# A change to a kernel

A Trainium2 kernel in raw Bass. Each change is traced through the code before it is run; then its result is given, and at the end why.

## The inputs

From the reference program:

~~~python
kernel_name = 'mk_xattn_ffn_d1_seqx_r8_1e18ba'
~~~

The reference program's inputs, by name, type and shape:

~~~text
x: float32 [4, 512, 128]
ctx_768: float32 [4, 77, 96]
L0_xattn_Wq: float32 [128, 128]
L0_xattn_bq: float32 [128]
L0_xattn_Wkv: float32 [256, 96]
L0_xattn_bkv: float32 [256]
L0_xattn_Wo: float32 [128, 128]
L0_xattn_bo: float32 [128]
L0_ffn_gate_w: float32 [8, 128]
L0_ffn_wg: float32 [8, 512, 128]
L0_ffn_wu: float32 [8, 512, 128]
L0_ffn_wd: float32 [8, 128, 512]
~~~

## The kernel

This version passes the check below. Parts that the changes do not touch are left out, as marked.

~~~python
from contextlib import ExitStack
import concourse.bass as bass
from concourse import mybir
ALU = mybir.AluOpType
ACT = mybir.ActivationFunctionType
F32 = mybir.dt.float32
F32R = mybir.dt.float32r
BF16 = mybir.dt.bfloat16
U32 = mybir.dt.uint32
X = mybir.AxisListType.X
P = 128
B, L, D = 4, 512, 128
LT = L // P
NT = B * LT
M, C = 77, 96
H, DH = 16, 8
G = 4
QD = H // G
E, I, TOPK = 8, 512, 2
IC = I // P
# ... lines 21 to 23 left out
SPAN = B * L + P
TILES = B * L * TOPK // P + E - 1
DUMMY = TILES - B * L * TOPK // P
ROWW = D + 2
RET = B * L * TOPK
LAST = TILES - 1
# ... lines 30 to 37 stand in the diff
    with ExitStack() as ctx:
        def sb(name, shape, dt=F32):
            return ctx.enter_context(nc.sbuf_tensor(name, shape, dt))
        def sem(name):
            return ctx.enter_context(nc.semaphore(name))
        xb = sb("xb", [P, B, LT, D])
# ... lines 44 to 50 left out
        bo_s = sb("bo_s", [P, D])
        gateT_s = sb("gateT_s", [D, E])
        wgu_s = sb("wgu_s", [D, STAGED, 2 * I])
# ... lines 54 to 60 stand in the diff
        ones = sb("ones", [P, P], BF16)
        negpow = sb("negpow", [P, LT])
        low_rows = sb("low_rows", [P, G])
# ... lines 64 to 72 left out
        qt = sb("qt", [P, 2, L])
        qhi = sb("qhi", [P, L], F32R)
        qlo = sb("qlo", [P, L], F32R)
# ... lines 76 to 82 stand in the diff
        nmT = sb("nmT", [2 * H, 2, L], F32R)
        ER = 4
        ex = sb("ex", [M, ER, 2, L])
        osb = sb("osb", [P, 2, L])
        stack_in = osb[:].rearrange("p a (i r) -> p a i r", r=P)
# ... lines 88 to 94 stand in the diff
        rstd2 = sb("rstd2", [P, LT])
        xs = sb("xs", [P, NT, TOPK, ROWW])
        xn = xs[:, :, 0, 0:D].rearrange("p (b t) d -> p b t d", b=B)
        yb = xs[:].rearrange("p t k w -> p (t k w)")[:, 0:NT * TOPK * D].rearrange("p (t k d) -> p t k d", k=TOPK, d=D)
# ... lines 99 to 105 left out
        gap = sb("gap", [P, LT])
        gexp = sb("gexp", [P, LT])
        gden = sb("gden", [P, LT])
        head = sb("head", [P, E])
# ... lines 110 to 113 left out
        base = sb("base", [P, E])
        steps128 = sb("steps128", [1, NT])
        tile_no = sb("tile_no", [1, TILES])
# ... lines 117 to 144 stand in the diff
        s_dve = sem("s_dve")
        s_stat1 = sem("s_stat1"); s_rstd1 = sem("s_rstd1"); s_xn = sem("s_xn"); s_xb = sem("s_xb")
        s_kps = sem("s_kps"); s_kr = sem("s_kr"); s_ksr = sem("s_ksr"); s_kz = sem("s_kz")
        s_ks = sem("s_ks"); s_ks2 = sem("s_ks2")
# ... lines 149 to 151 left out
        s_l = sem("s_l"); s_mx = sem("s_mx"); s_nt = sem("s_nt"); s_nmp = sem("s_nmp"); s_nm = sem("s_nm")
        s_nmd = [sem(f"s_nmd{n}") for n in range(2)]
        s_s = sem("s_s"); s_e = sem("s_e"); s_pv = sem("s_pv"); s_osb = sem("s_osb")
        s_ot = sem("s_ot"); s_an = sem("s_an"); s_at = sem("s_at"); s_anT = sem("s_anT")
        s_wo = sem("s_wo"); s_x2 = sem("s_x2"); s_stat2 = sem("s_stat2"); s_rstd2 = sem("s_rstd2")
# ... lines 157 to 174 stand in the diff
                    [("R", b, lt, i) for lt in range(LT) for i in range(QD)] + [("T", b)])
# ... lines 176 to 182 stand in the diff
        queue = []
        for n in range(B * PAIRS + 1):
# ... lines 185 to 198 left out
            if n in (2, 5):
                steps.append(("N", 2 + n // 4))
            if n in split_at:
# ... lines 202 to 228 stand in the diff
            for t in range(STOP, LAST + 3):
                step(t, t)
        def at_least(eng, s, value):
            if not isinstance(value, int) or value > 0:
                eng.wait_ge(s, value)
        block = ctx.enter_context(nc.Block())
        @block.sync
        def _(sp):
# ... lines 237 to 247 left out
            for b in range(B):
# ... lines 249 to 252 left out
                if b == 0:
# ... lines 254 to 256 left out
                    sp.dma_start(xg[E * SPAN:E * SPAN + P * DUMMY, :].rearrange("(n p) w -> p n w", p=P),
                                 padrow[:, None, :].to_broadcast([P, DUMMY, ROWW])).then_inc(s_padw, 16)
                if b == 1:
# ... lines 260 to 271 stand in the diff
                at_least(sp, s_t, t - 1)
# ... lines 273 to 292 stand in the diff
            pool.memset(ident[:], 0.0).then_inc(s_pool, 1)
            pool.memset(before[:], 1.0).then_inc(s_pool, 1)
# ... lines 295 to 337 left out
            pool.iota(steps128[:], [[P, NT]], base=0, channel_multiplier=0,
                      allow_small_or_imprecise_dtypes=True).then_inc(s_cst, 1)
# ... lines 340 to 345 stand in the diff
                    rstd_1(b)
# ... lines 347 to 351 left out
            def rstd_2(b):
                pool.wait_ge(s_stat2, b + 1)
                if b:
                    pool.wait_ge(s_xs, b)
                pool.tensor_tensor(rstd2[:], ve2[:], negpow[:], ALU.pow).then_inc(s_rstd2, 1)
# ... lines 357 to 384 stand in the diff
            pe.wait_ge(s_id, 1)
# ... lines 386 to 399 stand in the diff
                    nc.tensor.matmul(st[:, i, 0:B * M], wk_s[:, i, :], ctxT_s[:], start=True, stop=True).then_inc(s_kps, 1)
                elif kind == "VP":
                    pe.wait_ge(s_wvo, 16 * 5)
                    for n in range(B):
                        last = nc.tensor.matmul(opv[0:M, D * n:D * n + D], ctxT_s[:, M * n:M * n + M], wv_s[:], start=True, stop=True)
# ... lines 405 to 420 left out
                elif kind == "R":
                    lt, i = s[2], s[3]
                    pe.wait_ge(s_qs, QD * b + i + 1)
# ... lines 424 to 431 stand in the diff
                        last = nc.tensor.transpose(w[0:2 * H, P * t:P * t + P],
                                                   nmp[:, b % 2, t].bitcast(F32).rearrange("p a h -> p (a h)"), ident[:])
                    last.then_inc(s_nt, 1)
                elif kind == "S":
                    n = PAIRS * b + s[2]
                    i = s[2] // 2
                    pe.wait_ge(s_nmd[b % 2], 32 * (b // 2 + 1))
# ... lines 439 to 445 stand in the diff
                    i = s[2] // 2
# ... lines 447 to 450 left out
                    for g in range(2 * (n % 2), 2 * (n % 2) + 2):
                        last = nc.tensor.matmul(opv[32 * g:32 * g + 32, :], vp[:, b, i // 2, i % 2, g, :],
# ... lines 453 to 482 left out
                elif kind == "K":
# ... lines 484 to 490 left out
                    for t in range(LT):
# ... lines 492 to 542 stand in the diff
            def high_part(e):
                act.wait_ge(s_wgu[e], 16)
# ... lines 545 to 555 stand in the diff
                act.dma_start(dst[:], src).then_inc(s_wq, 16)
# ... lines 557 to 559 left out
            nc.scalar.copy(stack_s[:], stack_in).then_inc(s_stack, 1)
# ... lines 561 to 567 stand in the diff
                    nc.scalar.copy(kr[:, i, :], st[:, i, 0:B * M]).then_inc(s_kr, 1)
                elif kind == "KB":
                    i = s[1]
                    act.wait_ge(s_kz, i + 1)
# ... lines 572 to 578 stand in the diff
                    for hf in range(2):
                        for j in range(2):
                            last = nc.scalar.copy(vp[:, :, hf, j, :, 16 * j:16 * j + DH],
                                                  opv[0:M, :].rearrange("m (b q g d) -> m b q g d", b=B, q=QD, g=G)[:, :, 2 * hf + j])
# ... lines 583 to 588 stand in the diff
                        act.wait_ge(s_pq, b - 1)
                    nc.scalar.copy(xnT[:, b % 2, :], w[:]).then_inc(s_xnT, 1)
# ... lines 591 to 625 left out
                elif kind == "Y":
                    act.wait_ge(s_x2t, b + 1)
# ... lines 628 to 657 stand in the diff
            chain = [0]
            def link(ins):
                chain[0] += 1
                ins.then_inc(s_dve, 1)
                dve.wait_ge(s_dve, chain[0])
            V = nc.vector
# ... lines 664 to 672 left out
            def norm1(b):
                dve.wait_ge(s_stat1, b + 1)
                dve.wait_ge(s_rstd1, b + 1)
                for t in range(LT):
                    ins = V.tensor_scalar(xn[:, b, t, :], xb[:, b, t, :], mv1[:, b, t, 0:1], rstd1[:, b, t:t + 1],
                                          ALU.subtract, ALU.mult)
                ins.then_inc(s_xn, 1)
# ... lines 680 to 685 stand in the diff
                V.memset(ks[:, i].rearrange("p b g m -> p (b g m)").bitcast(F32), 0.0).then_inc(s_kz, 1)
# ... lines 687 to 699 stand in the diff
                    if i == 0:
# ... lines 701 to 703 left out
                elif kind == "KB":
                    i = s[1]
                    dve.wait_ge(s_kz, i + 1)
# ... lines 707 to 713 stand in the diff
                elif kind == "R":
# ... lines 715 to 724 left out
                elif kind == "O":
# ... lines 726 to 731 left out
                    V.tensor_tensor(an[:, :, hf], o[:, :, :, 0:DH],
                                    rd[:, hf][:, :, :, None].to_broadcast([P, LT, 2 * G, DH]), ALU.mult).then_inc(s_an, 1)
# ... lines 734 to 743 stand in the diff
                    link(ins)
# ... lines 745 to 761 stand in the diff
                        ins = V.max(top[:, t, :], lg[:, t, :])
                    link(ins)
                    if b:
                        dve.wait_ge(s_gexp, b)
                    V.tensor_tensor(gap[:], top[:, :, 1], top[:, :, 0], ALU.subtract).then_inc(s_gap, 1)
                    for t in range(LT):
# ... lines 768 to 773 stand in the diff
                    link(ins)
                    V.tensor_tensor(chosen[:], pick[:, 0], pick[:, 1], ALU.add).then_inc(s_chosen, 1)
                    dve.wait_ge(s_gexp, b + 1)
                    link(V.tensor_scalar(gden[:], gexp[:], 1.0, None, ALU.add))
                    tb = slice(LT * b, LT * b + LT)
# ... lines 779 to 781 left out
                elif kind == "K":
# ... lines 783 to 787 left out
                    for k in range(TOPK):
                        ins = V.tensor_tensor(posk[:, k], pick[:, k], pos[:], ALU.mult)
                    link(ins)
                    for k in range(TOPK):
# ... lines 792 to 837 stand in the diff
    f = np.float32
# ... lines 839 to 848 left out
        for first in (ROW_HI, ROW_LO, ROW_KLO):
# ... lines 850 to 872 left out
    return dict(x=x, ctxT=ctxT, wq=np.ascontiguousarray(Wq.T), bq=np.ascontiguousarray(bq.reshape(D, 1)), stack=stack, wk=wk, wv=wv, wo=wo, bo=bo, gateT=gateT, wgu=wgu, wd=wdT, low=low)
# ... lines 874 to 883 left out
~~~

## The check

Each version is built for the chip and then run in the instruction-level simulator with its race detector on. The run must end, and the outputs must be finite and agree with the reference within bounds. A version can fail by a data race, a semaphore race, a deadlock, NaN or inf, wrong values, a read of memory that it has not written, or a refusal by the build. The simulator fills memory that was never written with NaN and refuses most reads of bytes that still belong to an earlier tile.

## Change 1, to the kernel above

~~~diff
--- before.py
+++ after.py
@@ -30,8 +30,13 @@
 BEFORE = 5
 STAGED = 4
 WARM = 24
-FILL = {"A": 8, "W": 6, "Y": 34, "G": 6, "K": 14}
-FILL_TILES = 16
+PHASE_AT = (0, 8, 16, TILES)
+PHASE_BATCHES = (2, 3, 4)
+for _n in range(2):
+    assert (PHASE_BATCHES[_n] * L * TOPK - E * (P - 1)) // P >= PHASE_AT[_n + 1]
+PHASE_MAX = max(b - a for a, b in zip(PHASE_AT, PHASE_AT[1:]))
+EULER = 2.718281828459045
+YR = 4
 def xattn_moe(nc, x, ctxT, wq, bq, stack, wk, wv, wo, bo, gateT, wgu, wd, low, out):
     xg = nc.dram_tensor("xg", (E * SPAN + DUMMY * P, ROWW), F32, kind="Internal").ap()
     yr = nc.dram_tensor("yr", (RET + P, D), F32, kind="Internal").ap()
@@ -54,7 +59,7 @@
         split = sb("split", [P, E, 2, 2 * I], F32R)
         whi, wlo = split[:, :, 0], split[:, :, 1]
         split_words = split[:].rearrange("p e n w -> p (e n w)")
-        KS, KS_AT = QD * B * G * M, E * 2 * 2 * I - QD * B * G * M
+        KS, KS_AT = QD * (B - 1) * G * M, E * 2 * 2 * I - QD * (B - 1) * G * M
         wd_s = sb("wd_s", [P, E, IC * D])
         ident = sb("ident", [P, P])
         before = sb("before", [P, P], BF16)
@@ -76,7 +81,10 @@
         Q_AT = 4
         qs = [split[:, Q_AT].rearrange("p n (i l) -> p (n i) l", l=L), sb("qs_odd", [P, QD, L], F32R)]
         kr = split_words[:, 0:QD * B * M].rearrange("p (n m) -> p n m", n=QD)
-        ks = split_words[:, KS_AT:KS_AT + KS].rearrange("p (i b g m) -> p i b g m", i=QD, b=B, g=G)
+        ks = split_words[:, KS_AT:KS_AT + KS].rearrange("p (i b g m) -> p i b g m", i=QD, b=B - 1, g=G)
+        ks_last = sb("ks_last", [P, QD, G, M], F32R)
+        def keys(b):
+            return ks[:, :, b] if b < B - 1 else ks_last[:]
         vp = sb("vp", [M, B, 2, 2, G, 32])
         nmx = sb("nmx", [P, 2, LT, G, QD])
         nmp = sb("nmp", [P, 2, LT, 2, G * QD], F32R)
@@ -88,7 +96,8 @@
         rd = sb("rd", [P, 2, LT, 2 * G])
         an = sb("an", [P, LT, 2, 2 * G, DH])
         anT = sb("anT", [D, L])
-        x2 = sb("x2", [P, B, LT, D])
+        x2_even = sb("x2_even", [P, 2, LT, D])
+        x2 = [x2_even[:, 0], xb[:, 1], x2_even[:, 1], xb[:, 3]]
         stat2 = sb("stat2", [P, LT, 6])
         mv2 = sb("mv2", [P, LT, 2])
         ve2 = sb("ve2", [P, LT])
@@ -117,28 +126,31 @@
         count = sb("count", [1, E])
         more = sb("more", [1, E, NT])
         ntile = sb("ntile", [1, E])
+        used = sb("used", [1, E + 1])
+        taken = sb("taken", [1, E + 1])
+        moved = sb("moved", [1, E])
+        euler = sb("euler", [P, LT])
         one8 = sb("one8", [1, E])
         tile_end = sb("tile_end", [1, E])
-        ended = sb("ended", [1, TILES, E])
+        ended = sb("ended", [1, PHASE_MAX, E])
         skip = sb("skip", [1, E])
-        skipped = sb("skipped", [1, TILES, E])
-        expf = sb("expf", [1, TILES])
-        blkf = sb("blkf", [1, TILES])
+        skipped = sb("skipped", [1, PHASE_MAX, E])
+        expf = sb("expf", [1, PHASE_MAX])
+        blkf = sb("blkf", [1, PHASE_MAX])
         tile_expert = sb("tile_expert", [1, TILES], U32)
         tile_block = sb("tile_block", [1, TILES], U32)
         pad_at = sb("pad_at", [1, E], U32)
         padrow = sb("padrow", [P, ROWW])
         warm = sb("warm", [P, 1])
         xt = xb[:, 0].rearrange("p t d -> p (t d)")[:, 0:2 * ROWW].rearrange("p (n w) -> p n w", n=2)
-        ysb = xb[:, 2, 0:2]
+        ysb = xb[:, 2, 0:YR]
         ehi, elo = qs[1][:, 0, 0:2 * P].rearrange("p (n m) -> p n m", n=2), qs[1][:, 1, 0:2 * P].rearrange("p (n m) -> p n m", n=2)
         meta = sb("meta", [P, TILES, 2])
         sg, hid, hT = qt, osb, xnT
-        ridx = sb("ridx", [P, 2], U32)
+        ridx = sb("ridx", [P, YR], U32)
         work = [ctx.enter_context(nc.psum_tensor(f"work{n}", [P, 512], F32)) for n in range(3)]
         opv = ctx.enter_context(nc.psum_tensor("opv", [P, 512], F32))
         st = ctx.enter_context(nc.psum_tensor("st", [P, G, 512], F32))
-        hT_bank = [opv, work[2]]
         s_x = [sem(f"s_xin{b}") for b in range(B)]
         s_wk = sem("s_wk"); s_wq = sem("s_wq"); s_wvo = sem("s_wvo"); s_wgu = [sem(f"s_wgu{e}") for e in range(E)]; s_wd = sem("s_wd")
         s_id = sem("s_id"); s_cst = sem("s_cst"); s_pool = sem("s_pool")
@@ -157,18 +169,19 @@
         s_xs = sem("s_xs"); s_x2t = sem("s_x2t"); s_x2T = sem("s_x2T")
         s_g = sem("s_g"); s_lg = sem("s_lg"); s_gap = sem("s_gap"); s_gexp = sem("s_gexp"); s_prob = sem("s_prob")
         s_chosen = sem("s_chosen"); s_rk = sem("s_rk"); s_pos = sem("s_pos"); s_row = sem("s_row")
-        s_disp = sem("s_disp"); s_out = sem("s_out")
+        s_disp = [sem(f"s_disp{b}") for b in range(B)]; s_out = sem("s_out")
         s_warm = sem("s_warm"); s_pad = sem("s_pad"); s_padw = sem("s_padw"); s_tab = sem("s_tab")
         s_ld = [sem(f"s_ld{n}") for n in range(2)]
         s_meta = sem("s_meta")
         s_t = sem("s_t"); s_eT = sem("s_eT"); s_elo = sem("s_elo"); s_whi = sem("s_whi"); s_wlo = sem("s_wlo"); s_wlo2 = sem("s_wlo2"); s_gate = sem("s_gate"); s_up = sem("s_up")
         s_silu = sem("s_silu"); s_hid = sem("s_hid"); s_h = sem("s_h"); s_hT = sem("s_hT")
         s_d = sem("s_d"); s_y = sem("s_y")
-        s_ret = [sem(f"s_ret{n}") for n in range(2)]
+        s_ret = [sem(f"s_ret{n}") for n in range(YR)]
+        s_ks3 = sem("s_ks3"); s_second = sem("s_second");
         s_yb = [sem(f"s_yb{n}") for n in range(B)]
         s_fin = sem("s_fin")
         PAIRS, EARLY = H // 2, 3
-        split_at = dict(zip((3, 6, 7, 9, B * PAIRS - 6), range(Q_AT + 1)))
+        split_at = dict(zip((3, 6, 7, 9, 25, 26, 27, 28), range(E)))
         ON_POOL = Q_AT
         def to_scores(b):
             rest = ([("Q", b, i) for i in range(QD)] +
@@ -176,7 +189,8 @@
             at = 12 if b else 21
             return rest[:at] + [("X", b + 1), ("P", b + 1)] * (b + 1 < B) + rest[at:]
         def from_values(b):
-            return [[("O", b, 0)], [("O", b, 1)], [("A", b)], [("W", b)], [], [("Y", b)], [("G", b)], [("K", b)]]
+            return [[("O", b, 0)], [("O", b, 1)], [("A", b)], [("W", b)], [], [("N2", b), ("Y", b)],
+                    [("G", b), ("G2", b)], [("K", b)]]
         steps = [("M", 0), ("KP", 0), ("N", 0), ("KP", 1), ("KP", 2), ("KP", 3), ("X", 0), ("KB", 0), ("P", 0), ("KB", 1), ("KB", 2), ("KB", 3)]
         first = to_scores(0)
         steps += first[:1] + [("M", 1)] + first[1:4] + [("N", 1)] + first[4:] + [("VP", 0)]
@@ -202,27 +216,38 @@
                 steps.append(("E", split_at[n]))
             if b and n < B * PAIRS:
                 steps += from_values(b - 1)[j]
-        for s in sum(from_values(B - 1), []):
-            steps += [("F", FILL.get(s[0], 0)), s]
-        late = [("E", e) for e in range(Q_AT + 1, E)]
+            if n == 2 * PAIRS + PAIRS - 1:
+                steps.append(("TB", 0))
+            if n == B * PAIRS - 1:
+                steps += [("O", B - 1, 0), ("L", -1), ("TB", 1)]
+        last = B - 1
+        for c, piece in enumerate(([("O", last, 1)], [("A", last)], [("W", last)], [("N2", last)], [("Y", last)], [("G", last)],
+                                   [("G2", last)], [("K", last)], [("TB", 2)])):
+            steps += [("L", c)] + piece
+        steps += [("L", c) for c in range(9, PHASE_AT[2] + 2)]
+        tail = {("O", last, 1), ("A", last), ("W", last), ("Y", last), ("G", last), ("K", last)}
         reader = {"X": (s_xnT, lambda b: b + 1), "P": (s_qt, lambda b: b + 1), "Q": (s_qs, lambda b, i: QD * b + i + 1),
                   "R": (s_mx, lambda b, lt, i: NT * b + QD * lt + i + 1), "T": (s_nm, lambda b: b + 1),
                   "O": (s_an, lambda b, h: 2 * b + h + 1), "A": (s_anT, lambda b: b + 1),
                   "W": (s_x2, lambda b: b + 1), "Y": (s_x2T, lambda b: b + 1),
                   "G": (s_lg, lambda b: b + 1), "K": (s_pos, lambda b: b + 1)}
         uses = [s for s in steps if s[0] in reader]
-        turn = {s: n for n, s in enumerate(uses)}
+        bank, earlier, held = {}, {}, [None, None, None]
+        for n, s in enumerate(uses):
+            bank[s] = 2 if s in tail else n % 3
+            earlier[s] = held[bank[s]]
+            held[bank[s]] = s
+        def read_out(eng, s):
+            if s:
+                who, value = reader[s[0]]
+                eng.wait_ge(who, value(*s[1:]))
+        free = [[s for s in uses if bank[s] == n][-1] for n in range(2)]
         def claim(eng, s):
-            n = turn[s]
-            if n >= 3:
-                who, value = reader[uses[n - 3][0]]
-                eng.wait_ge(who, value(*uses[n - 3][1:]))
-            return work[n % 3]
-        FIRST, STOP, UNROLL = 6, LAST, 4
-        assert (STOP - FIRST) % UNROLL == 0 and UNROLL % 2 == 0
+            read_out(eng, earlier[s])
+            return work[bank[s]]
+        FIRST, STOP, UNROLL = PHASE_AT[2] + 2, LAST, 4
+        assert (STOP - FIRST) % UNROLL == 0 and UNROLL % YR == 0
         def pipeline(eng, step):
-            for t in range(-1, FIRST):
-                step(t, t)
             with eng.Fori(0, (STOP - FIRST) // UNROLL) as i:
                 for c in range(UNROLL):
                     step(UNROLL * i + FIRST + c, FIRST + c)
@@ -260,12 +285,6 @@
                     for e in range(STAGED, E):
                         sp.wait_ge(s_wlo, e - STAGED + 1)
                         load_wgu(e)
-            sp.wait_ge(s_tab, 1)
-            for e in range(0, E, 2):
-                at = sp.value_load(pad_at[0:1, e:e + 1], min_val=e * SPAN, max_val=e * SPAN + B * L)
-                sp.dma_start(xg[bass.ds(at, P), :], padrow[:]).then_inc(s_padw, 16)
-            sp.wait_ge(s_padw, 16 * (E + 1))
-            sp.wait_ge(s_disp, 16 * NT * TOPK)
             blocks = xg.rearrange("(n p) w -> n p w", p=P)
             def load(t, c):
                 blk = sp.value_load(tile_block[0:1, bass.ds(t, 1)], min_val=0, max_val=E * SPAN // P + DUMMY - 1)
@@ -273,20 +292,38 @@
                 at_least(sp, s_meta, t - 1)
                 sp.dma_start(xt[:, c % 2, :],
                              blocks[bass.ds(blk, 1)].rearrange("a p w -> (a p) w")).then_inc(s_ld[c % 2], 16)
-            load(0, 0)
-            load(1, 1)
-            with sp.Fori(1, (TILES - 1) // 2) as i:
+            def pads():
+                sp.wait_ge(s_tab, 3)
+                for e in range(E):
+                    at = sp.value_load(pad_at[0:1, e:e + 1], min_val=e * SPAN, max_val=e * SPAN + B * L)
+                    sp.dma_start(xg[bass.ds(at, P), :], padrow[:]).then_inc(s_padw, 16)
+            for t in range(FIRST):
+                if t == PHASE_AT[0]:
+                    sp.wait_ge(s_tab, 1)
+                    sp.wait_ge(s_x2, 1)
+                    for b in range(PHASE_BATCHES[0]):
+                        sp.wait_ge(s_disp[b], 16 * LT * TOPK)
+                elif t == PHASE_AT[1]:
+                    sp.wait_ge(s_tab, 2)
+                    sp.wait_ge(s_disp[2], 16 * LT * TOPK)
+                elif t == PHASE_AT[2] - 3:
+                    pads()
+                elif t == PHASE_AT[2]:
+                    sp.wait_ge(s_disp[3], 16 * LT * TOPK)
+                    sp.wait_ge(s_padw, 16 * (E + 1))
+                load(t, t)
+            with sp.Fori(FIRST // 2, (TILES - 1) // 2) as i:
                 for c in range(2):
-                    load(2 * i + c, 2 + c)
+                    load(2 * i + c, FIRST + c)
             load(LAST, LAST)
-            for n in range(2):
-                sp.wait_ge(s_ret[n], 16 * ((TILES + 1 - n) // 2))
+            for n in range(YR):
+                sp.wait_ge(s_ret[n], 16 * ((TILES + YR - 1 - n) // YR))
             for b in range(B):
                 sp.dma_start(yb[:, LT * b:LT * b + LT].rearrange("p t k d -> p t (k d)"),
                              yr[TOPK * L * b:TOPK * L * (b + 1), :].rearrange("(t p k) d -> p t (k d)", p=P, k=TOPK)).then_inc(s_yb[b], 16)
             for b in range(B):
                 sp.wait_ge(s_fin, 2 * b + 2)
-                sp.dma_start(out[b].rearrange("(t p) d -> p t d", p=P), x2[:, b]).then_inc(s_out, 16)
+                sp.dma_start(out[b].rearrange("(t p) d -> p t d", p=P), x2[b]).then_inc(s_out, 16)
             sp.wait_ge(s_out, 16 * B)
         @block.gpsimd
         def _(pool):
@@ -340,6 +377,17 @@
             pool.iota(tile_no[:], [[1, TILES]], base=0, channel_multiplier=0,
                       allow_small_or_imprecise_dtypes=True).then_inc(s_cst, 1)
             pool.memset(one8[:], 1.0).then_inc(s_cst, 1)
+            pool.memset(euler[:], EULER).then_inc(s_pool, 1)
+            pool.memset(used[:], 0.0).then_inc(s_cst, 1)
+            pool.memset(taken[:], 0.0).then_inc(s_cst, 1)
+            pool.memset(ks_last[:].bitcast(F32), 0.0).then_inc(s_pool, 1)
+            done += 2
+            pool.wait_ge(s_pool, done)
+            pool.wait_ge(s_ksr, QD)
+            for g in range(G):
+                r = slice(32 * g, 32 * g + 32)
+                pool.tensor_copy(ks_last[r, :, g, :], kr[r, :, M * (B - 1):M * B].bitcast(F32)).then_inc(s_ks3, 1)
+                pool.wait_ge(s_ks3, g + 1)
             pool.wait_ge(s_wvo, 16 * 5)
             for b in range(B):
                 if b >= 2:
@@ -357,28 +405,52 @@
             def dispatch(b, n):
                 t, k = LT * b + n // TOPK, n % TOPK
                 pool.indirect_dma_start(out=xg, out_offset=bass.IndirectOffsetOnAxis(ap=row[:, t, k:k + 1], axis=0),
-                                        in_=xs[:, t, k, :], in_offset=None).then_inc(s_disp, 16)
-            for b in range(B):
-                if b < B - 1:
-                    rstd_2(b)
+                                        in_=xs[:, t, k, :], in_offset=None).then_inc(s_disp[b], 16)
+            def second(b):
+                tb = slice(LT * b, LT * b + LT)
                 pool.wait_ge(s_xs, b + 1)
-                pool.tensor_copy(xs[:, LT * b:LT * b + LT, 1, 0:D], xs[:, LT * b:LT * b + LT, 0, 0:D]).then_inc(s_pool, 1)
-                done += 1
-                pool.wait_ge(s_pool, done)
+                pool.tensor_copy(xs[:, tb, 1, 0:D], xs[:, tb, 0, 0:D]).then_inc(s_second, 1)
+            def rows_ready(b):
+                pool.wait_ge(s_second, b + 1)
                 pool.wait_ge(s_prob, b + 1)
                 pool.wait_ge(s_row, b + 1)
-                for n in range(LT * TOPK):
-                    if b == B - 2 and n == BEFORE:
-                        rstd_2(b + 1)
-                    dispatch(b, n)
             last_row = pool.to_reg(RET - 1)
             def step(t, c):
                 if c >= 2:
+                    slot = (c - 2) % YR
                     pool.wait_ge(s_y, t - 1)
                     pool.nop(nofuse=True)
-                    pool.indirect_dma_start(out=yr, out_offset=bass.IndirectOffsetOnAxis(ap=ridx[:, c % 2:c % 2 + 1], axis=0),
-                                            in_=ysb[:, c % 2, :], in_offset=None,
-                                            bounds_check=last_row, oob_is_err=False).then_inc(s_ret[c % 2], 16)
+                    pool.indirect_dma_start(out=yr, out_offset=bass.IndirectOffsetOnAxis(ap=ridx[:, slot:slot + 1], axis=0),
+                                            in_=ysb[:, slot, :], in_offset=None,
+                                            bounds_check=last_row, oob_is_err=False).then_inc(s_ret[slot], 16)
+            for b in range(B - 1):
+                if b < B - 2:
+                    rstd_2(b)
+                second(b)
+                rows_ready(b)
+                for n in range(LT * TOPK):
+                    if b == B - 3 and n == BEFORE:
+                        rstd_2(b + 1)
+                    if b == B - 2 and n == LT * TOPK - 1:
+                        step(2, 2)
+                    dispatch(b, n)
+            b = B - 1
+            rstd_2(b)
+            step(3, 3)
+            second(b)
+            step(4, 4)
+            step(5, 5)
+            pool.wait_ge(s_gap, B)
+            pool.tensor_tensor(gexp[:], euler[:], gap[:], ALU.pow).then_inc(s_gexp, 1)
+            step(6, 6)
+            step(7, 7)
+            rows_ready(b)
+            for n in range(LT * TOPK):
+                dispatch(b, n)
+                if n % 2:
+                    step(8 + n // 2, 8 + n // 2)
+            for t in range(8 + LT * TOPK // 2, FIRST):
+                step(t, t)
             pipeline(pool, step)
         @block.tensor
         def _(pe):
@@ -386,14 +458,64 @@
             def fill(count):
                 for n in range(count):
                     nc.tensor.transpose(st[:, 3, 0:P], ident[:], ident[:])
+            down_expert = [pe.alloc_register(f"down_expert{n}") for n in range(2)]
+            expert = {}
+            def step(t, c):
+                if c == -1:
+                    read_out(pe, free[0])
+                elif c == 0:
+                    pe.wait_ge(s_e, PAIRS * B)
+                    pe.wait_ge(s_wd, 16 * E)
+                    pe.wait_ge(s_wlo, ON_POOL)
+                    pe.wait_ge(s_wlo2, E - ON_POOL)
+                elif c == 1:
+                    pe.wait_ge(s_osb, 2 * B)
+                elif c == 2:
+                    read_out(pe, free[1])
+                if c in PHASE_AT[:-1]:
+                    pe.wait_ge(s_tab, PHASE_AT.index(c) + 1)
+                if 0 <= c <= LAST:
+                    e = pe.value_load(tile_expert[0:1, bass.ds(t, 1)], min_val=0, max_val=E - 1)
+                    expert[c] = e
+                    pe.wait_ge(s_elo, t + 1)
+                    for n, done in ((0, s_gate), (1, s_up)):
+                        whi_e, wlo_e = (w[:, bass.ds(e, 1), I * n:I * n + I].rearrange("p a n -> p (a n)") for w in (whi, wlo))
+                        nc.tensor.matmul(st[:, 2 * n + c % 2, :], ehi[:, c % 2, :], whi_e, start=True, stop=False)
+                        nc.tensor.matmul(st[:, 2 * n + c % 2, :], ehi[:, c % 2, :], wlo_e, start=False, stop=False)
+                        nc.tensor.matmul(st[:, 2 * n + c % 2, :], elo[:, c % 2, :], whi_e, start=False, stop=True).then_inc(done, 1)
+                if c + 1 <= LAST:
+                    pe.wait_ge(s_ld[(c + 1) % 2], 8 * (t + 1 - (c + 1) % 2) + 16)
+                    nc.tensor.transpose(work[0][:, 0:P], xt[:, (c + 1) % 2, 0:D], ident[:]).then_inc(s_t, 1)
+                if 1 <= c <= LAST + 1:
+                    pe.wait_ge(s_hid, t)
+                    at_least(pe, s_hT, t - 1)
+                    for n in range(IC):
+                        last = nc.tensor.transpose(opv[:, P * n:P * n + P], hid[:, (c + 1) % 2, P * n:P * n + P], ident[:])
+                    last.then_inc(s_h, 1)
+                if c >= 2:
+                    if isinstance(t, int) and STOP <= c < STOP + 2:
+                        down_e = pe.value_load(tile_expert[0:1, t - 2:t - 1], min_val=0, max_val=E - 1)
+                    elif not isinstance(t, int) and c < FIRST + 2:
+                        down_e = bass.RuntimeValue.of_register_unchecked(down_expert[c % 2], min_val=0, max_val=E - 1)
+                    else:
+                        down_e = expert[c - 2]
+                    pe.wait_ge(s_hT, t - 1)
+                    at_least(pe, s_y, t - 2)
+                    for n in range(IC):
+                        last = nc.tensor.matmul(work[1][:, 0:D], hT[:, c % 2, P * n:P * n + P],
+                                                wd_s[:, bass.ds(down_e, 1), D * n:D * n + D].rearrange("p a n -> p (a n)"),
+                                                start=(n == 0), stop=(n == IC - 1))
+                    last.then_inc(s_d, 1)
+                if c in (FIRST - 2, FIRST - 1, FIRST + UNROLL - 2, FIRST + UNROLL - 1):
+                    pe.reg_mov(down_expert[c % 2], e)
             fill(WARM)
             for s in steps:
                 kind = s[0]
                 b = s[1]
                 if kind in reader:
                     w = claim(pe, s)
-                if kind == "F":
-                    fill(s[1])
+                if kind == "L":
+                    step(b, b)
                 elif kind == "KP":
                     i = s[1]
                     pe.wait_ge(s_wk, 16 * 4)
@@ -424,8 +546,10 @@
                     if b == 0:
                         pe.wait_ge(s_ks, 2 * (i + 1))
                         pe.wait_ge(s_ks2, 2 * (i + 1))
+                    elif b == B - 1:
+                        pe.wait_ge(s_ks3, G)
                     nc.tensor.matmul(w[:, 0:G * M], qs[b % 2][:, i, P * lt:P * lt + P],
-                                     ks[:, i, b].rearrange("p g m -> p (g m)"), start=True, stop=True).then_inc(s_l, 1)
+                                     keys(b)[:, i].rearrange("p g m -> p (g m)"), start=True, stop=True).then_inc(s_l, 1)
                 elif kind == "T":
                     pe.wait_ge(s_nmp, b + 1)
                     for t in range(LT):
@@ -439,7 +563,7 @@
                     if n >= 2:
                         pe.wait_ge(s_e, n - 1)
                     for g in range(2 * (n % 2), 2 * (n % 2) + 2):
-                        last = nc.tensor.matmul(st[0:M, g, :], ks[:, i, b, g, :], qs[b % 2][:, i, :], start=True, stop=True)
+                        last = nc.tensor.matmul(st[0:M, g, :], keys(b)[:, i, g, :], qs[b % 2][:, i, :], start=True, stop=True)
                     last.then_inc(s_s, 1)
                 elif kind == "V":
                     n = PAIRS * b + s[2]
@@ -492,51 +616,6 @@
                         last = nc.tensor.matmul(w[:, LT * E:LT * E + E], ones[:], chosen[:, t, :],
                                                 start=(t == 0), stop=(t == LT - 1))
                     last.then_inc(s_rk, 1)
-            pe.wait_ge(s_e, PAIRS * B)
-            pe.wait_ge(s_osb, 2 * B)
-            pe.wait_ge(s_pos, B)
-            pe.wait_ge(s_wd, 16 * E)
-            pe.wait_ge(s_wlo, ON_POOL)
-            pe.wait_ge(s_wlo2, E - ON_POOL)
-            pe.wait_ge(s_tab, 1)
-            pe.wait_ge(s_padw, 16 * (E + 1))
-            fill(FILL_TILES)
-            down_expert = [pe.alloc_register(f"down_expert{n}") for n in range(2)]
-            expert = {}
-            def step(t, c):
-                if 0 <= c <= LAST:
-                    e = pe.value_load(tile_expert[0:1, bass.ds(t, 1)], min_val=0, max_val=E - 1)
-                    expert[c] = e
-                    pe.wait_ge(s_elo, t + 1)
-                    for n, done in ((0, s_gate), (1, s_up)):
-                        whi_e, wlo_e = (w[:, bass.ds(e, 1), I * n:I * n + I].rearrange("p a n -> p (a n)") for w in (whi, wlo))
-                        nc.tensor.matmul(st[:, 2 * n + c % 2, :], ehi[:, c % 2, :], whi_e, start=True, stop=False)
-                        nc.tensor.matmul(st[:, 2 * n + c % 2, :], ehi[:, c % 2, :], wlo_e, start=False, stop=False)
-                        nc.tensor.matmul(st[:, 2 * n + c % 2, :], elo[:, c % 2, :], whi_e, start=False, stop=True).then_inc(done, 1)
-                if c + 1 <= LAST:
-                    pe.wait_ge(s_ld[(c + 1) % 2], 8 * (t + 1 - (c + 1) % 2) + 16)
-                    nc.tensor.transpose(work[0][:, 0:P], xt[:, (c + 1) % 2, 0:D], ident[:]).then_inc(s_t, 1)
-                if 1 <= c <= LAST + 1:
-                    pe.wait_ge(s_hid, t)
-                    for n in range(IC):
-                        last = nc.tensor.transpose(hT_bank[(c + 1) % 2][:, P * n:P * n + P], hid[:, (c + 1) % 2, P * n:P * n + P], ident[:])
-                    last.then_inc(s_h, 1)
-                if c >= 2:
-                    if isinstance(t, int) and STOP <= c < STOP + 2:
-                        down_e = pe.value_load(tile_expert[0:1, t - 2:t - 1], min_val=0, max_val=E - 1)
-                    elif not isinstance(t, int) and c < FIRST + 2:
-                        down_e = bass.RuntimeValue.of_register_unchecked(down_expert[c % 2], min_val=0, max_val=E - 1)
-                    else:
-                        down_e = expert[c - 2]
-                    pe.wait_ge(s_hT, t - 1)
-                    at_least(pe, s_y, t - 2)
-                    for n in range(IC):
-                        last = nc.tensor.matmul(work[1][:, 0:D], hT[:, c % 2, P * n:P * n + P],
-                                                wd_s[:, bass.ds(down_e, 1), D * n:D * n + D].rearrange("p a n -> p (a n)"),
-                                                start=(n == 0), stop=(n == IC - 1))
-                    last.then_inc(s_d, 1)
-                if c in (FIRST - 2, FIRST - 1, FIRST + UNROLL - 2, FIRST + UNROLL - 1):
-                    pe.reg_mov(down_expert[c % 2], e)
             pipeline(pe, step)
         @block.scalar
         def _(act):
@@ -545,11 +624,28 @@
                 if e == 0:
                     act.wait_ge(s_ks, 2 * QD)
                     act.wait_ge(s_ks2, 2 * QD)
-                elif e == Q_AT:
+                    act.wait_ge(s_ks3, G)
+                elif e >= Q_AT:
                     act.wait_ge(s_s, PAIRS * (B - 1))
-                elif e > Q_AT:
+                nc.scalar.copy(whi[:, e], wgu_s[:, e % STAGED]).then_inc(s_whi, 1)
+            def step(t, c):
+                if c == -1:
                     act.wait_ge(s_s, PAIRS * B)
-                nc.scalar.copy(whi[:, e], wgu_s[:, e % STAGED]).then_inc(s_whi, 1)
+                if 0 <= c <= LAST:
+                    act.wait_ge(s_gate, t + 1)
+                    at_least(act, s_hid, t - 1)
+                    nc.scalar.activation(sg[:, c % 2, :], st[:, c % 2, :], ACT.Silu).then_inc(s_silu, 1)
+                if c + 1 <= LAST:
+                    act.wait_ge(s_t, t + 2)
+                    at_least(act, s_up, t)
+                    nc.scalar.copy(ehi[:, (c + 1) % 2, :], work[0][:, 0:P]).then_inc(s_eT, 1)
+                if c == -1:
+                    act.wait_ge(s_pad, 1)
+                    nc.scalar.activation(warm[:], padrow[:, 0:1], ACT.Silu).then_inc(s_warm, 1)
+                if 1 <= c <= LAST + 1:
+                    act.wait_ge(s_h, t)
+                    at_least(act, s_d, t - 2)
+                    nc.scalar.copy(hT[:, (c + 1) % 2, :], opv[:]).then_inc(s_hT, 1)
             for dst, src in ((ctxT_s[C:C + 1], ctxT[C:C + 1]), (wk_s[C:C + 1], wk[C:C + 1])):
                 act.dma_start(dst, src).then_inc(s_wk, 16)
             for dst, src in ((wq_s, wq), (bq_s, bq)):
@@ -561,7 +657,7 @@
             for s in steps:
                 kind = s[0]
                 b = s[1]
-                w = work[turn[s] % 3] if s in turn else None
+                w = work[bank[s]] if s in bank else None
                 if kind == "KP":
                     i = s[1]
                     act.wait_ge(s_kps, i + 1)
@@ -572,7 +668,7 @@
                     act.wait_ge(s_ksr, i + 1)
                     for g in range(2, G):
                         r = slice(32 * g, 32 * g + 32)
-                        nc.scalar.copy(ks[r, i, :, g, :], kr[r, i, :].bitcast(F32).rearrange("p (b m) -> p b m", b=B)).then_inc(s_ks2, 1)
+                        nc.scalar.copy(ks[r, i, :, g, :], kr[r, i, 0:M * (B - 1)].bitcast(F32).rearrange("p (b m) -> p b m", b=B - 1)).then_inc(s_ks2, 1)
                 elif kind == "VP":
                     act.wait_ge(s_vps, 1)
                     act.wait_ge(s_cst, 2)
@@ -583,6 +679,8 @@
                     last.then_inc(s_vp, 1)
                 elif kind == "E":
                     high_part(b)
+                elif kind == "L":
+                    step(b, b)
                 elif kind == "X":
                     act.wait_ge(s_xT, b + 1)
                     if b >= 2:
@@ -628,30 +726,9 @@
                     if b:
                         act.wait_ge(s_g, b)
                     nc.scalar.copy(x2T[:], w[:]).then_inc(s_x2T, 1)
-                elif kind == "G":
+                elif kind == "G" and b < B - 1:
                     act.wait_ge(s_gap, b + 1)
                     nc.scalar.activation(gexp[:], gap[:], ACT.Exp).then_inc(s_gexp, 1)
-            for s in late:
-                high_part(s[1])
-            act.wait_ge(s_pad, 1)
-            nc.scalar.activation(warm[:], padrow[:, 0:1], ACT.Silu).then_inc(s_warm, 1)
-            act.wait_ge(s_tab, 1)
-            for e in range(1, E, 2):
-                at = act.value_load(pad_at[0:1, e:e + 1], min_val=e * SPAN, max_val=e * SPAN + B * L)
-                act.dma_start(xg[bass.ds(at, P), :], padrow[:]).then_inc(s_padw, 16)
-            def step(t, c):
-                if 0 <= c <= LAST:
-                    act.wait_ge(s_gate, t + 1)
-                    at_least(act, s_hid, t - 1)
-                    nc.scalar.activation(sg[:, c % 2, :], st[:, c % 2, :], ACT.Silu).then_inc(s_silu, 1)
-                if c + 1 <= LAST:
-                    act.wait_ge(s_t, t + 2)
-                    at_least(act, s_up, t)
-                    nc.scalar.copy(ehi[:, (c + 1) % 2, :], work[0][:, 0:P]).then_inc(s_eT, 1)
-                if 1 <= c <= LAST + 1:
-                    act.wait_ge(s_h, t)
-                    at_least(act, s_d, t - 2)
-                    nc.scalar.copy(hT[:, (c + 1) % 2, :], hT_bank[(c + 1) % 2][:]).then_inc(s_hT, 1)
             pipeline(act, step)
         @block.vector
         def _(dve):
@@ -680,6 +757,53 @@
             def low_part(e):
                 dve.wait_ge(s_whi, e + 1)
                 V.tensor_tensor(wlo[:, e], wgu_s[:, e % STAGED], whi[:, e].bitcast(F32), ALU.subtract).then_inc(s_wlo2, 1)
+            def step(t, c):
+                if c + 1 <= LAST:
+                    dve.wait_ge(s_eT, t + 2)
+                    at_least(dve, s_up, t)
+                    V.tensor_tensor(elo[:, (c + 1) % 2, :], work[0][:, 0:P], ehi[:, (c + 1) % 2, :].bitcast(F32), ALU.subtract).then_inc(s_elo, 1)
+                if 0 <= c <= LAST:
+                    dve.wait_ge(s_silu, t + 1)
+                    dve.wait_ge(s_up, t + 1)
+                    at_least(dve, s_h, t - 1)
+                    V.tensor_tensor(hid[:, c % 2, :], st[:, 2 + c % 2, :], sg[:, c % 2, :], ALU.mult).then_inc(s_hid, 1)
+                if c >= 2:
+                    dve.wait_ge(s_d, t - 1)
+                    slot = (c - 2) % YR
+                    at_least(dve, s_ret[slot], 16 // YR * (t - 2 - slot))
+                    dve.wait_ge(s_meta, t - 1)
+                    V.tensor_copy(ridx[:, slot:slot + 1], meta[:, bass.ds(t - 2, 1), 1])
+                    V.tensor_scalar(ysb[:, slot, :], work[1][:, 0:D], meta[:, bass.ds(t - 2, 1), 0], None, ALU.mult).then_inc(s_y, 1)
+                if c + 1 <= LAST:
+                    dve.wait_ge(s_ld[(c + 1) % 2], 8 * (t + 1 - (c + 1) % 2) + 16)
+                    V.tensor_copy(meta[:, bass.ds(t + 1, 1), :].rearrange("p a w -> p (a w)"), xt[:, (c + 1) % 2, D:D + 2]).then_inc(s_meta, 1)
+            def table(p):
+                first, n, left = PHASE_AT[p], PHASE_AT[p + 1] - PHASE_AT[p], p < len(PHASE_AT) - 2
+                js = PHASE_BATCHES[p] * L // P
+                link(V.tensor_tensor(count[:], head[0:1, :], base[0:1, :], ALU.subtract))
+                sizes = steps128[:, 1:js + 1] if left else steps128[:, 0:js]
+                link(V.tensor_tensor(more[:, :, 0:js], count[:, :, None].to_broadcast([1, E, js]),
+                                     sizes[:, None, :].to_broadcast([1, E, js]), ALU.is_ge if left else ALU.is_gt))
+                link(V.tensor_reduce(ntile[:], more[:, :, 0:js], X, ALU.add))
+                link(V.tensor_tensor(ntile[:], ntile[:], used[:, 0:E], ALU.subtract))
+                V.tensor_tensor(moved[:], used[:, 1:E + 1], used[:, 0:E], ALU.subtract)
+                link(V.tensor_scalar(skip[:], ntile[:], -1.0, float(SPAN // P), ALU.mult, ALU.add))
+                V.tensor_tensor(skip[:], skip[:], moved[:], ALU.add)
+                link(V.tensor_tensor_scan(tile_end[:], one8[:], ntile[:], 0.0, ALU.mult, ALU.add))
+                link(V.tensor_tensor(ended[:, 0:n], tile_end[:, None, :].to_broadcast([1, n, E]),
+                                     tile_no[:, 0:n, None].to_broadcast([1, n, E]), ALU.is_le))
+                V.tensor_reduce(expf[:, 0:n], ended[:, 0:n], X, ALU.add)
+                link(V.tensor_tensor(skipped[:, 0:n], ended[:, 0:n], skip[:, None, :].to_broadcast([1, n, E]), ALU.mult))
+                link(V.tensor_reduce(blkf[:, 0:n], skipped[:, 0:n], X, ALU.add))
+                link(V.tensor_scalar(blkf[:, 0:n], blkf[:, 0:n], used[:, 0:1], None, ALU.add))
+                if left:
+                    link(V.tensor_scalar(taken[:, 1:E + 1], tile_end[:], float(n), None, ALU.min))
+                    link(V.tensor_tensor(used[:, 0:E], used[:, 0:E], taken[:, 1:E + 1], ALU.add))
+                    link(V.tensor_tensor(used[:, 0:E], used[:, 0:E], taken[:, 0:E], ALU.subtract))
+                else:
+                    V.tensor_copy(pad_at[:], head[0:1, :])
+                V.tensor_scalar(tile_expert[:, first:first + n], expf[:, 0:n], float(E - 1), None, ALU.min)
+                V.tensor_tensor(tile_block[:, first:first + n], blkf[:, 0:n], tile_no[:, 0:n], ALU.add).then_inc(s_tab, 1)
             dve.wait_ge(s_lowg, 2)
             V.tensor_reduce(low_row[:], low_rows[:], X, ALU.add).then_inc(s_low, 1)
             for i in range(QD):
@@ -687,13 +811,17 @@
             for s in steps:
                 kind = s[0]
                 b = s[1]
-                w = work[turn[s] % 3] if s in turn else None
+                w = work[bank[s]] if s in bank else None
                 if kind == "M":
                     stats1(b)
                 elif kind == "N":
                     norm1(b)
                 elif kind == "E" and b >= ON_POOL:
                     low_part(b)
+                elif kind == "TB":
+                    table(b)
+                elif kind == "L":
+                    step(b, b)
                 elif kind == "KP":
                     i = s[1]
                     dve.wait_ge(s_kr, i + 1)
@@ -707,7 +835,7 @@
                     dve.wait_ge(s_ksr, i + 1)
                     for g in range(2):
                         r = slice(32 * g, 32 * g + 32)
-                        V.tensor_copy(ks[r, i, :, g, :], kr[r, i, :].bitcast(F32).rearrange("p (b m) -> p b m", b=B)).then_inc(s_ks, 1)
+                        V.tensor_copy(ks[r, i, :, g, :], kr[r, i, 0:M * (B - 1)].bitcast(F32).rearrange("p (b m) -> p b m", b=B - 1)).then_inc(s_ks, 1)
                 elif kind == "P":
                     dve.wait_ge(s_qt, b + 1)
                     V.tensor_tensor(qlo[:], qt[:, 0, :], qhi[:].bitcast(F32), ALU.subtract).then_inc(s_qlo, 1)
@@ -734,10 +862,10 @@
                 elif kind == "W":
                     dve.wait_ge(s_wo, b + 1)
                     dve.wait_ge(s_xb, b + 1)
-                    V.tensor_tensor(x2[:, b], w[:].rearrange("p (t d) -> p t d", t=LT), xb[:, b], ALU.add).then_inc(s_x2, 1)
+                    V.tensor_tensor(x2[b], w[:].rearrange("p (t d) -> p t d", t=LT), xb[:, b], ALU.add).then_inc(s_x2, 1)
                     dve.wait_ge(s_x2, b + 1)
                     for t in range(LT):
-                        ins = V.bn_stats(stat2[:, t, :], x2[:, b, t, :])
+                        ins = V.bn_stats(stat2[:, t, :], x2[b][:, t, :])
                     link(ins)
                     for t in range(LT):
                         ins = V.bn_aggr(mv2[:, t, :], stat2[:, t, :])
@@ -745,17 +873,17 @@
                     if b:
                         dve.wait_ge(s_rstd2, b)
                     V.tensor_scalar(ve2[:], mv2[:, :, 1], EPS, None, ALU.add).then_inc(s_stat2, 1)
-                elif kind == "Y":
+                elif kind == "N2":
                     dve.wait_ge(s_rstd2, b + 1)
                     dve.wait_ge(s_stat2, b + 1)
                     for t in range(LT):
-                        ins = V.tensor_scalar(xs[:, LT * b + t, 0, 0:D], x2[:, b, t, :], mv2[:, t, 0:1], rstd2[:, t:t + 1],
+                        ins = V.tensor_scalar(xs[:, LT * b + t, 0, 0:D], x2[b][:, t, :], mv2[:, t, 0:1], rstd2[:, t:t + 1],
                                               ALU.subtract, ALU.mult)
                     ins.then_inc(s_xs, 1)
                 elif kind == "G":
                     dve.wait_ge(s_g, b + 1)
                     if b == 0:
-                        dve.wait_ge(s_cst, 11)
+                        dve.wait_ge(s_cst, 13)
                     V.tensor_copy(lg[:], w[:, 0:LT * E].rearrange("p (t e) -> p t e", t=LT)).then_inc(s_lg, 1)
                     dve.wait_ge(s_lg, b + 1)
                     for t in range(LT):
@@ -768,6 +896,7 @@
                         ins = V.max_index(topi[:, t, :], top[:, t, :], lg[:, t, :])
                     link(ins)
                     link(V.tensor_copy(topf[:], topi[:, :, 0:TOPK]))
+                elif kind == "G2":
                     for k in range(TOPK):
                         ins = V.tensor_tensor(pick[:, k], topf[:, :, k:k + 1].to_broadcast([P, LT, E]),
                                               lane[:, None, :].to_broadcast([P, LT, E]), ALU.is_equal)
@@ -792,46 +921,11 @@
                         ins = V.tensor_reduce(rowf[:, k], posk[:, k], X, ALU.add)
                     link(ins)
                     V.tensor_copy(row[:, tb, :], rowf[:].rearrange("p k t -> p t k")).then_inc(s_row, 1)
-            link(V.tensor_tensor(count[:], head[0:1, :], base[0:1, :], ALU.subtract))
-            link(V.tensor_tensor(more[:], count[:, :, None].to_broadcast([1, E, NT]),
-                                 steps128[:, None, :].to_broadcast([1, E, NT]), ALU.is_gt))
-            link(V.tensor_reduce(ntile[:], more[:], X, ALU.add))
-            V.tensor_scalar(skip[:], ntile[:], -1.0, float(SPAN // P), ALU.mult, ALU.add)
-            link(V.tensor_tensor_scan(tile_end[:], one8[:], ntile[:], 0.0, ALU.mult, ALU.add))
-            link(V.tensor_tensor(ended[:], tile_end[:, None, :].to_broadcast([1, TILES, E]),
-                                 tile_no[:, :, None].to_broadcast([1, TILES, E]), ALU.is_le))
-            V.tensor_reduce(expf[:], ended[:], X, ALU.add)
-            link(V.tensor_tensor(skipped[:], ended[:], skip[:, None, :].to_broadcast([1, TILES, E]), ALU.mult))
-            link(V.tensor_reduce(blkf[:], skipped[:], X, ALU.add))
-            V.tensor_copy(pad_at[:], head[0:1, :])
-            V.tensor_scalar(tile_expert[:], expf[:], float(E - 1), None, ALU.min)
-            V.tensor_tensor(tile_block[:], blkf[:], tile_no[:], ALU.add).then_inc(s_tab, 1)
-            for s in late:
-                low_part(s[1])
-            def step(t, c):
-                if c + 1 <= LAST:
-                    dve.wait_ge(s_eT, t + 2)
-                    at_least(dve, s_up, t)
-                    V.tensor_tensor(elo[:, (c + 1) % 2, :], work[0][:, 0:P], ehi[:, (c + 1) % 2, :].bitcast(F32), ALU.subtract).then_inc(s_elo, 1)
-                if 0 <= c <= LAST:
-                    dve.wait_ge(s_silu, t + 1)
-                    dve.wait_ge(s_up, t + 1)
-                    at_least(dve, s_h, t - 1)
-                    V.tensor_tensor(hid[:, c % 2, :], st[:, 2 + c % 2, :], sg[:, c % 2, :], ALU.mult).then_inc(s_hid, 1)
-                if c >= 2:
-                    dve.wait_ge(s_d, t - 1)
-                    at_least(dve, s_ret[c % 2], 8 * (t - 2 - c % 2))
-                    dve.wait_ge(s_meta, t - 1)
-                    V.tensor_copy(ridx[:, c % 2:c % 2 + 1], meta[:, bass.ds(t - 2, 1), 1])
-                    V.tensor_scalar(ysb[:, c % 2, :], work[1][:, 0:D], meta[:, bass.ds(t - 2, 1), 0], None, ALU.mult).then_inc(s_y, 1)
-                if c + 1 <= LAST:
-                    dve.wait_ge(s_ld[(c + 1) % 2], 8 * (t + 1 - (c + 1) % 2) + 16)
-                    V.tensor_copy(meta[:, bass.ds(t + 1, 1), :].rearrange("p a w -> p (a w)"), xt[:, (c + 1) % 2, D:D + 2]).then_inc(s_meta, 1)
             pipeline(dve, step)
             for b in range(B):
                 dve.wait_ge(s_yb[b], 16)
                 for k in range(TOPK):
-                    V.tensor_tensor(x2[:, b], x2[:, b], yb[:, LT * b:LT * b + LT, k, :], ALU.add).then_inc(s_fin, 1)
+                    V.tensor_tensor(x2[b], x2[b], yb[:, LT * b:LT * b + LT, k, :], ALU.add).then_inc(s_fin, 1)
                     dve.wait_ge(s_fin, 2 * b + k + 1)
 def _layout(inputs):
     import numpy as np
~~~

### Trace

1. The hunks in order.
- Constants: `PHASE_AT = (0, 8, 16, TILES)`, `PHASE_BATCHES`, `YR = 4`; the fills go.
- `ks` shrinks to 3 batches; `ks_last` holds batch 3.
- `x2` becomes a list over `x2_even` and `xb[:, 1]`, `xb[:, 3]`.
- New `used`, `taken`, `moved`, `euler`; smaller tables; `ysb` and `ridx` get 4 slots; `hT_bank` goes.
- `s_disp` per batch, four `s_ret`, `s_ks3`, `s_second`.
- Step list: `E` at 25 to 28, `N2`, `G2`, `TB`, `L`; tail users take PSUM bank 2; `FIRST = 18`.
- SP: phased loads, all pads. Pool: `ks_last`, pow for batch 3, interleaved scatter.
- PE, ACT, DVE: `step` moves up; `table(p)` three times.

2. Constants. TILES = 32 + 7 = 39, LAST = STOP = 38. (38 - 18) % 4 = 0 and 4 % 4 = 0. The asserts give (2048 - 1016)//128 = 8 and (3072 - 1016)//128 = 16, so both hold. PHASE_MAX = 23. The SP loop `Fori(9, 19)` loads tiles 18 to 37, then 38.

3. Space. `ks_last` adds 4928 bytes, `x2` gives back 4096, `ended` and `skipped` 512 each, and `expf` and `blkf` 64 each. The new small rows add about 124 and `ridx` 8. Net growth is below zero.

4. Split overlay. `KS` = 3696 words, `KS_AT` = 12688, so `ks` lies in experts 6 and 7; `qs[0]` is expert 4; `kr` is words 0 to 1231 of expert 0. Could `E` 4 to 7 at n = 25 to 28 overwrite live queries or keys? `act.wait_ge(s_s, PAIRS * (B - 1))` is 24, so every score matmul of batches 0 to 2 has ended, with the R matmuls issued earlier. Batch 3 reads `qs[1]` and `ks_last`. DVE writes `wlo` only after `s_whi`. Expert 0 also waits `s_ks3, G`, covering Pool's read of `kr`. Closed.

5. `ks_last`: Pool memsets it, adds 2 to `done`, waits, waits `s_ksr` 4, and copies four 32-partition blocks, each [32, 4, 77]. Does the wait cycle with DVE? KP 3 on DVE follows `("N", 0)`, which needs `rstd_1(0)`. The printed call in the Pool loop sits under `if b >= 2:`, so batches 0 and 1 are served elsewhere, in omitted lines. No cycle appears in printed code. PE waits `s_ks3, G` in R of batch 3, before its S steps.

6. Aliases. `xt` is `xb[:, 0]`: SP waits `s_x2, 1`, so W(0) has read it. `ysb` covers all of `xb[:, 2]`: W(2) is at n = 27 on DVE and step 2 is in the tail after `dve.wait_ge(s_x2, b + 1)`. `x2[2]` is `x2_even[:, 1]`, untouched by it. W(1) and W(3) write exactly over their own input. `ehi` in `qs[1]` follows `act.wait_ge(s_s, PAIRS * B)`, and `elo` follows `s_eT`.

7. `hid` is `osb`. Step 0 writes slot 0, after O(3,0) on DVE; step 1 writes slot 1, after O(3,1) in list order. The transpose lines of O are omitted, but its DVE part needs their result. PE waits `s_osb, 2 * B` before it uses `opv` at c = 1.

8. PSUM. `work[0]` is claimed at c = -1 by `read_out(pe, free[0])`, `work[1]` at c = 2. The last non-tail use is O(3,0), before `("L", -1)`; later users are all in bank 2, chained by `earlier`. Next `work[0]` transpose: `s_elo, t + 1` precedes it. Single `opv`: `at_least(pe, s_hT, t - 1)` holds tile t-1's transposes until ACT copied t-2. `st` banks: `elo` of tile t is issued by DVE after `hid` of t-2, and PE waited for that `s_hid` at step t-1. `s_e` 32 guards the first use. No two engines meet in a bank.

9. Slots by number. For t = 6, DVE waits `s_ret[0]` >= 4*(6-2-0) = 16, given by Pool `step(2, 2)`. For t = 7, `s_ret[1]` >= 16. For t = 10, `s_ret[0]` >= 32, from steps 2 and 6. In the loop at t = 18, slot 0, 64: steps 2, 6, 10, 14. Final waits are 10, 10, 10, 9 scatters, total 39. At most one DMA per slot is in flight, which is how the Trainium skill (DMA: Bandwidth & Descriptors) asks for completion counts to be used.

10. Deadlock between Pool and DVE in the tail? DVE order: L2, W, L3, N2, L4, L5, G, L6, G2, L7, K, L8, TB 2. Pool: `step(2)` needs L2; last batch-2 dispatch; `rstd_2(3)` needs W; step 3 needs L3; `second(3)` needs N2, which needs `rstd_2(3)`, already issued; steps 4 and 5; pow needs G; step 6 needs L6; step 7 needs L7, after G2, which needs the pow; rows need K; step 8 needs L8. Each wait points backwards. Earlier, `rstd_2(2)` at batch 1, n = 5 waits for W(2) at n = 27, and the remaining dispatches are first needed by L -1 at n = 31. Acyclic.

11. SP. Load 8 needs TB 1 and `s_disp[2]`; its last dispatch follows `step(2, 2)`, needing only loads up to 3. Pads at t = 13 need TB 2, after L8, which uses load 9 only. Load 16 needs `s_disp[3]`; those dispatches need at most L11. No cycle.

12. Table arithmetic. Phase 0 counts full tiles with steps 128 to 1024. For expert e the block is tile_no + used[0] + sum over earlier of (17 - ntile + used[i+1] - used[i]) = 17e + used[e] + local index. `taken` is a clipped cumulative sum with `taken[0]` = 0, so its difference is tiles taken per expert. In the last phase past the end, `used[8]` = 0 leaves 136 + (tile_no - N), at most 136 + 6, inside the 7 dummy blocks. `moved` and `skip` are read after a linked intervening op.

13. DRAM. Batch 2 scatters overlap phase 0 loads, but loads read full blocks below the count already dispatched, and later rows lie at or above head. Pads start at the final head. The rows are disjoint.

14. `gexp`: Pool writes it after `s_gap, B`; batch 2's readers ended before, as `rows_ready(2)` waited `s_prob` 3. Increment 4 cannot overtake ACT's third, since DVE waited for 3. `euler`'s memset is covered by `done`; `used` and `taken` by `s_cst` 13.

15. Registers. `down_expert[0]` is set at c = 16 and 20, read at c = 18; 38 and 39 reload. Eighteen static `value_load`s raise register use; whether the builder frees them is not shown, a small residual risk.

16. No fault was met. The riskiest new access is `ysb`/`ridx` reuse interleaved with the batch 3 router, closed by `at_least(dve, s_ret[slot], 16 // YR * (t - 2 - slot))` and the Pool order in step 10. The forecast is a pass, with doubt kept for omitted lines.

Verdict before the run: it passes the check (chance of passing: 77 in 100).

### Result

The version passed the check. It also gave the right result on a Trainium2 chip.

## Why change 1 passed

A near version failed with a data race:

~~~text
RaceCondition: Serialization hazard (Pool instruction with Q7 core 0 reading SBUF partitions 32-47 then Pool instruction with Q7 core 2 reading SBUF partitions 32-47): the earlier instruction is Pool instruction #38 and engine Pool is only synchronized with Pool instructions through #36 when the current instruction issues; two Q7 cores both reading, or both writing, the same 16 SBUF partitions at the same time can corrupt data and hang the Pool engine (seen on trn2 hardware). Make the Pool engine wait for the earlier instruction's completion before it issues the current one.
Earlier instruction:
[cut]
~~~

From that version to this one:

~~~diff
--- before.py
+++ after.py
@@ -388,4 +388,5 @@
                 r = slice(32 * g, 32 * g + 32)
                 pool.tensor_copy(ks_last[r, :, g, :], kr[r, :, M * (B - 1):M * B].bitcast(F32)).then_inc(s_ks3, 1)
+                pool.wait_ge(s_ks3, g + 1)
             pool.wait_ge(s_wvo, 16 * 5)
             for b in range(B):
@@ -499,4 +500,5 @@
                     else:
                         down_e = expert[c - 2]
+                    pe.wait_ge(s_hT, t - 1)
                     at_least(pe, s_y, t - 2)
                     for n in range(IC):
~~~

The easiest place to break was the new Pool block that fills `ks_last`. Its four `tensor_copy` calls start at partitions 0, 32, 64 and 96. Per the settled rule, a Pool compute instruction's Q7 cores are counted from the operand's start partition. The `g` = 1 copy therefore reads partitions 32-47 of `kr` with core 0, whereas an instruction starting at partition 0 reads 32-47 with core 2.

That is the message's pair. Instruction #38 is likely the `g` = 1 copy. The second instruction is cut off; likely it is a later full-height Pool instruction. The copies themselves touch disjoint partitions.

The near version lacked `pool.wait_ge(s_ks3, g + 1)`, so Pool was synchronized only through #36. With the line, `s_ks3` reaches 4 before Pool goes on. The rule comes from the message; the Trainium skill's GPSIMD page supports it by saying that consecutive Pool instructions are no barrier between cores.

The other added line, `pe.wait_ge(s_hT, t - 1)`, repeats the wait before the transposes except at c = 40, where that branch is skipped: step 39 waited for 38, and the last down matmul needs 39. Its absence alone was not run.

The trace in hindsight. The forecast was right, but no step tested the risk that the near version shows. Step 5 only says Pool "copies four 32-partition blocks"; it looks for a cycle and for the PE wait, not at Q7 cores on shared partitions. Step 8 covers the `opv` wait but not the last read of `hT` at c = 40. Steps 9 and 10 recount correctly: 10 + 10 + 10 + 9 = 39 scatters, and every tail wait points backwards.

Step 3 is false: the small rows add "about 124" bytes; 9 + 9 + 8 + 4 words are 120. Net growth stays below zero, at -192.

Steps 5 and 7 rested partly on left-out lines. The pass settles step 15's doubt about registers.

To carry over. When a change adds Pool compute instructions that start at different partitions, map each operand's Q7 cores from its start partition, and check that Pool waits for their completion before another core reads the same 16 partitions that they read, or writes the same 16 that they write.
